# A change to a kernel

A Trainium2 kernel in raw Bass. Each change is traced through the code before it is run; then its result is given, and at the end why.

## The inputs

From the reference program:

~~~python
kernel_name = 'mk_dlrm_tower_d1_rec_r8_8ade28'
~~~

The reference program's inputs, by name, type and shape:

~~~text
r_dense_x: float32 [2048, 128]
ids: int32 [2048, 26]
tbl_0: float32 [1000, 128]
tbl_1: float32 [1000, 128]
tbl_2: float32 [1250, 128]
tbl_3: float32 [12500, 128]
tbl_4: float32 [1000, 128]
tbl_5: float32 [12500, 128]
tbl_6: float32 [125000, 128]
tbl_7: float32 [12500, 128]
tbl_8: float32 [1000, 128]
tbl_9: float32 [1000, 128]
tbl_10: float32 [12500, 128]
tbl_11: float32 [12500, 128]
tbl_12: float32 [1250, 128]
tbl_13: float32 [1000, 128]
tbl_14: float32 [1250, 128]
tbl_15: float32 [1250, 128]
tbl_16: float32 [1250, 128]
tbl_17: float32 [1000, 128]
tbl_18: float32 [1250, 128]
tbl_19: float32 [12500, 128]
tbl_20: float32 [1250, 128]
tbl_21: float32 [1000, 128]
tbl_22: float32 [1250, 128]
tbl_23: float32 [1000, 128]
tbl_24: float32 [12500, 128]
tbl_25: float32 [1250, 128]
W_top1: float32 [479, 512]
b_top1: float32 [512]
W_top2: float32 [512, 256]
b_top2: float32 [256]
W_top3: float32 [256, 1]
~~~

## The kernel

This version passes the check below.

~~~python
from contextlib import ExitStack
import numpy as np
import concourse.bass as bass
from concourse import mybir
F32 = mybir.dt.float32
F32R = mybir.dt.float32r
F16 = mybir.dt.float16
I32 = mybir.dt.int32
ALU = mybir.AluOpType
ACT = mybir.ActivationFunctionType
P = 128
BATCH = 2048
DIM = 128
TABLES = 26
NF = TABLES + 1
QUARTERS = 4
TILES = 4
QCOLS = TILES * P
HID1, HID2 = 512, 256
ONE_HOT = [0, 1, 4, 8, 9, 13]
ONE_HOT_ROWS = 1000
GATHERED = [f for f in range(TABLES) if f not in ONE_HOT]
FEATURES = ONE_HOT + GATHERED + [TABLES]
NO = len(ONE_HOT)
NG = len(GATHERED)
CHUNKS = 8
CROWS = ONE_HOT_ROWS // CHUNKS
OH_BUFS = 3 if NO % 3 == 0 else 4
DVE_AHEAD = OH_BUFS - 1
RAW_BUFS = 3
SBLK = 4
GROUPS = P // SBLK
T_UNITS = [(a, min(8, NG - a)) for a in range(0, NG, 8)]
G_UNITS = 4
G_PER_UNIT = GROUPS // G_UNITS
UNITS = len(T_UNITS) + G_UNITS
HALF_G = 2 * GROUPS
NK = (NF - 1) // 2
ZCOLS = NF + NK
IROWS = 9
PCHUNK = IROWS * NK
PCHUNKS = NF // IROWS
HALF = QCOLS // 2
MLP_USES = HID1 // P + HID2 // P + 1
Z_STORES = 16 * 2 * SBLK
LEAD = 4
DVE_UNIT = 1
def chunks_in(t):
    return list(range(NO * CHUNKS * (t - 2) // 2, NO * CHUNKS * (t - 1) // 2))
def chunks_due(n, products):
    return LEAD + products * (n - LEAD) // GROUPS
def reads(tile, u):
    act = [v for v in range(u + 1) if v != DVE_UNIT]
    dve = [v for v in range(u + 1) if v == DVE_UNIT or v >= len(T_UNITS)]
    return (UNITS - 1) * tile + len(act), (G_UNITS + 1) * tile + len(dve)
FPAD = 32
def pair_rows():
    rows = []
    for i in range(NF):
        for k in range(1, NK + 1):
            a, b = sorted((FEATURES[i], FEATURES[(i + k) % NF]))
            rows.append(a * (NF - 1) - a * (a - 1) // 2 + b - a - 1)
    return np.array(rows + list(range(len(rows), len(rows) + DIM)))
def dlrm(nc, dense_cols, ids, ids_rows, tables, w1, b1, w2, b2, w3, out):
    with ExitStack() as ctx:
        def sb(name, shape, dt=F32):
            return ctx.enter_context(nc.sbuf_tensor(name, shape, dt))
        def ps(name, shape):
            return ctx.enter_context(nc.psum_tensor(name, shape, F32))
        def sem(name):
            return ctx.enter_context(nc.semaphore(name))
        tab_hi = sb("tab_hi", [P, NO, CHUNKS, DIM], F32R)
        tab_lo = sb("tab_lo", [P, NO, CHUNKS, DIM], F32R)
        looked_up = sb("looked_up", [P, 2, NO, QCOLS])
        rows = sb("rows", [P, TILES, NG, DIM])
        ct = sb("ct", [P, 2, GROUPS, SBLK, FPAD])
        z = sb("z", [P, 2, NF, HALF_G])
        pairs = sb("pairs", [PCHUNK, PCHUNKS, QCOLS])
        dense_t = sb("dense_t", [P, BATCH])
        h1 = sb("h1", [P, HID1 // P, HALF])
        h2 = sb("h2", [P, HID2 // P, HALF])
        w1_sb = sb("w1_sb", [P, PCHUNKS + 1, HID1])
        w2_sb = sb("w2_sb", [P, HID1 // P, HID2])
        w3_sb = sb("w3_sb", [P, HID2 // P])
        b1_sb = sb("b1_sb", [P, HID1 // P])
        b2_sb = sb("b2_sb", [P, HID2 // P])
        one_hot = sb("one_hot", [CROWS, OH_BUFS, QCOLS], F32R)
        small = sb("small", [33, BATCH // 2])
        ids16 = small[0:NO, :].bitcast(F16)
        y = small[32:33, 0:HALF]
        zero = sb("zero", [P, 1])
        pick = sb("pick", [NO, NO, CROWS], F16)
        row_no_i = sb("row_no_i", [P, CHUNKS], I32)
        row_no = sb("row_no", [P, CHUNKS])
        ident = sb("ident", [P, P])
        idx = sb("idx", [P, TILES, TABLES], I32)
        raw = z[:].rearrange("p h f g -> p (h f g)")[:, 0:RAW_BUFS * CHUNKS * DIM].rearrange(
            "p (r n) -> p r n", r=RAW_BUFS)
        ids_int = ct[0:NO, 0].rearrange("p g s f -> p (g s f)")[:, 0:BATCH].bitcast(I32)
        ring = [ps(f"ring{r}", [P, 2, 512]) for r in range(2)]
        spread_ids = ps("spread_ids", [P, 512])
        table_out = ps("table_out", [P, 512])
        mlp = [ps(f"mlp{r}", [P, 512]) for r in range(2)]
        z_dram = nc.dram_tensor("z_dram", [2, NF, ZCOLS, SBLK, HALF_G], F32, kind="Internal").ap()
        idx_loaded = [sem(f"idx_loaded{t}") for t in range(TILES)]
        dense_loaded = sem("dense_loaded")
        gathered = [sem(f"gathered{t}") for t in range(TILES)]
        ids_loaded = sem("ids_loaded")
        ids_converted = sem("ids_converted")
        raw_loaded = [sem(f"raw_loaded{r}") for r in range(RAW_BUFS)]
        hi_made = sem("hi_made")
        lo_made = sem("lo_made")
        cleared = sem("cleared")
        consts_made = sem("consts_made")
        row_no_made = sem("row_no_made")
        zero_made = sem("zero_made")
        padding_made = sem("padding_made")
        weights_loaded = sem("weights_loaded")
        ids_spread = sem("ids_spread")
        one_hot_made = sem("one_hot_made")
        one_hot_used = sem("one_hot_used")
        table_read = sem("table_read")
        placed = sem("placed")
        ring_filled = sem("ring_filled")
        ring_read_act = sem("ring_read_act")
        ring_read_dve = sem("ring_read_dve")
        z_stored = [sem(f"z_stored{h}") for h in range(2)]
        pairs_loaded = [sem(f"pairs_loaded{h}") for h in range(2)]
        mlp_filled = sem("mlp_filled")
        mlp_read = sem("mlp_read")
        y_stored = sem("y_stored")
        settled = sem("settled")
        block = ctx.enter_context(nc.Block())
        def settle(eng):
            eng.sem_inc(settled, 1)
        def rows_read(q, t):
            return UNITS * (q * TILES + t) + len(T_UNITS)
        def table_rows(f):
            return tables[f].rearrange("(p c) d -> p (c d)", c=CHUNKS)
        def issued_before(n, chunks):
            return min(p for p in range(GROUPS + 1) if chunks_due(len(chunks), p) > n)
        def transposed_unit(t, u):
            first, n = T_UNITS[u]
            dst = ct[:, t % 2].rearrange("p g s f -> p f s g")[:, NO + first:NO + first + n]
            src = ring[(UNITS * t + u) % 2][:].rearrange("p b n -> p (b n)")[:, 0:n * P]
            return dst, src.rearrange("p (k s g) -> p k s g", k=n, s=SBLK)
        def gram_view(r, s):
            return ring[r][32 * s:32 * s + NF, :, 0:4 * SBLK * NF].rearrange(
                "p b (g s f) -> p b g s f", g=4, s=SBLK)[:, :, :, s, :]
        def z_view(t, gu, s):
            at = (t % 2) * GROUPS + gu * G_PER_UNIT
            return z[32 * s:32 * s + NF, t // 2, :, at:at + G_PER_UNIT].rearrange(
                "p f (b g) -> p b g f", b=2)
        @block.sync
        def _(sp):
            def regroup(q, t):
                h = t // 2
                by_act, by_dve = reads(q * TILES + t, UNITS - 1)
                sp.wait_ge(mlp_filled, MLP_USES * (2 * q + h) + 1)
                settle(sp)
                for s in range(SBLK):
                    if s == 0:
                        sp.wait_ge(ring_read_act, by_act)
                        settle(sp)
                    if s == SBLK // 2:
                        sp.wait_ge(ring_read_dve, by_dve)
                        settle(sp)
                    block = z[32 * s:32 * s + NF, h, :, :]
                    dst = z_dram[h, :, :, s, :]
                    sp.dma_start(dst[:, 0:NF, :], block).then_inc(z_stored[h], 16)
                    sp.dma_start(dst[:, NF:ZCOLS, :], block[:, 0:NK, :]).then_inc(z_stored[h], 16)
                sp.wait_ge(z_stored[h], Z_STORES * (q + 2))
                settle(sp)
                for c in range(PCHUNKS):
                    src = bass.AP(z_dram.tensor, z_dram[h, c * IROWS, c * IROWS + 1, 0, 0:1].offset,
                                  [[(ZCOLS + 1) * HALF, IROWS], [HALF, NK], [1, HALF]])
                    sp.dma_start(pairs[:, c, h * HALF:(h + 1) * HALF], src).then_inc(pairs_loaded[h], 16)
            def store_y(q, h):
                sp.wait_ge(mlp_read, MLP_USES * (2 * q + h + 1) + 1)
                settle(sp)
                dst = out[bass.ds(q * QCOLS + h * HALF, HALF), :].rearrange("(t s g) o -> o s t g", t=2, s=SBLK)
                sp.dma_start(dst, y.rearrange("o (s t g) -> o s t g", s=SBLK, t=2)).then_inc(y_stored, 16)
            sp.sem_inc(y_stored, 16)
            for h in range(2):
                sp.sem_inc(z_stored[h], Z_STORES)
            sp.dma_start(idx[:, 0, :], ids[0:P, :]).then_inc(idx_loaded[0], 16)
            sp.dma_start(ids_int, ids_rows).then_inc(ids_loaded, 16)
            for t in range(1, TILES):
                sp.dma_start(idx[:, t, :], ids[t * P:(t + 1) * P, :]).then_inc(idx_loaded[t], 16)
            for k, f in enumerate(ONE_HOT):
                if k == RAW_BUFS:
                    sp.dma_start(dense_t[:], dense_cols).then_inc(dense_loaded, 16)
                if k >= RAW_BUFS:
                    sp.wait_ge(lo_made, k - RAW_BUFS + 1)
                sp.dma_start(raw[0:CROWS, k % RAW_BUFS, :], table_rows(f)).then_inc(raw_loaded[k % RAW_BUFS], 16)
            for dst, src in (
                (w1_sb[0:PCHUNK, 0:PCHUNKS, :], w1[0:PCHUNK * PCHUNKS, :].rearrange("(c p) n -> p c n", p=PCHUNK)),
                (w1_sb[:, PCHUNKS, :], w1[PCHUNK * PCHUNKS:PCHUNK * PCHUNKS + DIM, :]),
                (w2_sb[:], w2.rearrange("(c p) n -> p c n", p=P)),
                (w3_sb[:], w3),
                (b1_sb[:], b1),
                (b2_sb[:], b2),
            ):
                sp.dma_start(dst, src).then_inc(weights_loaded, 16)
            regroup(0, 1)
            with sp.Fori(0, QUARTERS - 1) as q:
                regroup(q, TILES - 1)
                store_y(q, 0)
                regroup(q + 1, 1)
                store_y(q, 1)
            regroup(QUARTERS - 1, TILES - 1)
            store_y(QUARTERS - 1, 0)
            store_y(QUARTERS - 1, 1)
            sp.wait_ge(y_stored, 16 * (2 * QUARTERS + 1))
        @block.gpsimd
        def _(pool):
            pool.memset(ident[:], 0.0).then_inc(cleared, 1)
            pool.memset(pick[:], 0.0).then_inc(cleared, 1)
            pool.iota(row_no_i[:], [[1, CHUNKS]], base=0, channel_multiplier=CHUNKS).then_inc(consts_made, 1)
            pool.wait_ge(cleared, 2)
            pool.affine_select(out=ident[:], in_=ident[:], compare_op=ALU.not_equal, fill=1.0, base=0,
                               pattern=[[-1, P]], channel_multiplier=1).then_inc(consts_made, 1)
            pool.affine_select(out=pick[:], in_=pick[:], compare_op=ALU.not_equal, fill=1.0, base=0,
                               pattern=[[-1, NO], [0, CROWS]], channel_multiplier=1).then_inc(consts_made, 1)
            def gather(t):
                for s, f in enumerate(GATHERED):
                    pool.indirect_dma_start(
                        rows[:, t, s, :], None, tables[f],
                        bass.IndirectOffsetOnAxis(ap=idx[:, t, f:f + 1], axis=0)).then_inc(gathered[t], 16)
            for t in range(TILES):
                pool.wait_ge(idx_loaded[t], 16)
                gather(t)
            with pool.Fori(1, QUARTERS) as q:
                for t in range(TILES):
                    pool.wait_ge(ring_filled, rows_read(q - 1, t))
                    pool.wait_ge(idx_loaded[t], 16 * (q + 1))
                    settle(pool)
                    gather(t)
        @block.tensor
        def _(pe):
            def spread(q, k):
                pe.wait_ge(one_hot_made, CHUNKS * (q * NO + k))
                settle(pe)
                pe.matmul(spread_ids[0:CROWS, :], pick[:, k, :], ids16[:, bass.ds(q * QCOLS, QCOLS)],
                          start=True, stop=True).then_inc(ids_spread, 1)
            def look_up(q, k, c):
                if c == CHUNKS - 2 and k + 1 < NO:
                    spread(q, k + 1)
                pe.wait_ge(one_hot_made, CHUNKS * (q * NO + k) + c + 1)
                if c == 0:
                    pe.wait_ge(table_read, q * NO + k)
                hot = one_hot[:, (k * CHUNKS + c) % OH_BUFS, :]
                pe.matmul(table_out[:], tab_hi[0:CROWS, k, c, :], hot, start=(c == 0), stop=False)
                pe.matmul(table_out[:], tab_lo[0:CROWS, k, c, :], hot, start=False,
                          stop=(c == CHUNKS - 1)).then_inc(one_hot_used, 1)
            def ring_free(q, t, u):
                if isinstance(q, int) and q * TILES + t == 0 and u < 2:
                    return
                by_act, by_dve = reads(q * TILES + t, u - 2) if u >= 2 else reads(q * TILES + t - 1, UNITS + u - 2)
                v = (u - 2) % UNITS
                if v != DVE_UNIT:
                    pe.wait_ge(ring_read_act, by_act)
                if v == DVE_UNIT or v >= len(T_UNITS):
                    pe.wait_ge(ring_read_dve, by_dve)
            def tile(q, t, chunks=(), between=None):
                if chunks and chunks[0] == 0:
                    spread(q + 1, 0)
                pe.wait_ge(gathered[t], 16 * NG * (q + 1))
                for u, (first, n) in enumerate(T_UNITS):
                    r = (UNITS * t + u) % 2
                    ring_free(q, t, u)
                    for i in range(n):
                        mm = pe.transpose(ring[r][:, i // 4, (i % 4) * P:(i % 4 + 1) * P],
                                          rows[:, t, first + i, :], ident[:])
                    mm.then_inc(ring_filled, 1)
                done = 0
                def look_ups(due):
                    nonlocal done
                    while chunks and done < due:
                        look_up(q + 1, *divmod(chunks[done], CHUNKS))
                        done += 1
                look_ups(chunks_due(len(chunks), 0))
                if between:
                    between()
                for gu in range(G_UNITS):
                    u = len(T_UNITS) + gu
                    r = (UNITS * t + u) % 2
                    if gu == 0:
                        pe.wait_ge(placed, q * TILES + t + 1)
                        by_act, by_dve = reads(q * TILES + t, len(T_UNITS) - 1)
                        pe.wait_ge(ring_read_act, by_act)
                        pe.wait_ge(ring_read_dve, by_dve)
                    ring_free(q, t, u)
                    for i in range(G_PER_UNIT):
                        g = gu * G_PER_UNIT + i
                        left = ct[:, t % 2, g].rearrange("p s f -> p (s f)")
                        right = ct[:, t % 2, g, :, 0:NF]
                        n = SBLK * NF
                        mm = pe.matmul(ring[r][:, i // 4, (i % 4) * n:(i % 4 + 1) * n], left, right,
                                       start=True, stop=True)
                        if i == G_PER_UNIT - 1:
                            mm.then_inc(ring_filled, 1)
                        look_ups(chunks_due(len(chunks), g + 1))
            def mlp_layers(q, h):
                used = MLP_USES * (2 * q + h)
                n1, n2 = HID1 // P, HID2 // P
                def bank(j):
                    pe.wait_ge(mlp_read, used + j if h + j else MLP_USES * 2 * q + 1)
                    return mlp[(h * MLP_USES + j) % 2]
                pe.wait_ge(pairs_loaded[h], 16 * PCHUNKS * (q + 1))
                here = slice(h * HALF, (h + 1) * HALF)
                dense_half = dense_t[:, bass.ds(q * QCOLS + h * HALF, HALF)].rearrange(
                    "p (t s g) -> p s t g", t=2, s=SBLK)
                for m in range(n1):
                    acc = bank(m)
                    cols = slice(m * P, (m + 1) * P)
                    for c in range(PCHUNKS):
                        pe.matmul(acc[:, 0:HALF], w1_sb[0:PCHUNK, c, cols], pairs[:, c, here],
                                  start=(c == 0), stop=False)
                    pe.matmul(acc[:, 0:HALF], w1_sb[:, PCHUNKS, cols], dense_half,
                              start=False, stop=True).then_inc(mlp_filled, 1)
                for m in range(n2):
                    acc = bank(n1 + m)
                    for c in range(n1):
                        if m == 0:
                            pe.wait_ge(mlp_read, used + c + 2)
                        mm = pe.matmul(acc[:, 0:HALF], w2_sb[:, c, m * P:(m + 1) * P], h1[:, c, :],
                                       start=(c == 0), stop=(c == n1 - 1))
                    mm.then_inc(mlp_filled, 1)
                acc = bank(n1 + n2)
                for c in range(n2):
                    pe.wait_ge(mlp_read, used + n1 + c + 2)
                    mm = pe.matmul(acc[0:1, 0:HALF], w3_sb[:, c:c + 1], h2[:, c, :],
                                   start=(c == 0), stop=(c == n2 - 1))
                mm.then_inc(mlp_filled, 1)
            pe.sem_inc(mlp_filled, MLP_USES + 1)
            pe.wait_ge(consts_made, 3)
            pe.wait_ge(ids_converted, 1)
            spread(0, 0)
            for k in range(NO):
                pe.wait_ge(lo_made, k + 1)
                for c in range(CHUNKS):
                    look_up(0, k, c)
            pe.wait_ge(padding_made, 2)
            tile(0, 0)
            pe.wait_ge(weights_loaded, 16 * 6)
            tile(0, 1)
            with pe.Fori(0, QUARTERS - 1) as q:
                tile(q, 2, chunks_in(2))
                tile(q, 3, chunks_in(3))
                tile(q + 1, 0, between=lambda: mlp_layers(q, 0))
                tile(q + 1, 1, between=lambda: mlp_layers(q, 1))
            tile(QUARTERS - 1, 2)
            tile(QUARTERS - 1, 3)
            mlp_layers(QUARTERS - 1, 0)
            mlp_layers(QUARTERS - 1, 1)
        @block.scalar
        def _(act):
            def read_table(q, k):
                act.wait_ge(one_hot_used, CHUNKS * (q * NO + k + 1))
                settle(act)
                act.copy(looked_up[:, q % 2, k, :], table_out[:]).then_inc(table_read, 1)
            def tile(q, t, chunks=(), between=None):
                slot = ct[:, t % 2].rearrange("p g s f -> p f s g")
                last = [(k, chunks.index(k * CHUNKS + CHUNKS - 1)) for k in range(NO)
                        if k * CHUNKS + CHUNKS - 1 in chunks]
                for u in range(len(T_UNITS)):
                    if u != DVE_UNIT:
                        act.wait_ge(ring_filled, UNITS * (q * TILES + t) + u + 1)
                        act.copy(*transposed_unit(t, u)).then_inc(ring_read_act, 1)
                act.wait_ge(table_read, NO * (q + 1))
                settle(act)
                for k in range(NO):
                    act.copy(slot[:, k], looked_up[:, q % 2, k, t * P:(t + 1) * P].rearrange(
                        "p (s g) -> p s g", s=SBLK))
                act.copy(slot[:, NF - 1], dense_t[:, bass.ds((q * TILES + t) * P, P)].rearrange(
                    "p (s g) -> p s g", s=SBLK)).then_inc(placed, 1)
                if not isinstance(q, int) or q < QUARTERS - 1:
                    act.dma_start(idx[:, t, :], ids[bass.ds(((q + 1) % QUARTERS * TILES + t) * P, P), :]).then_inc(
                        idx_loaded[t], 16)
                if between:
                    between()
                for gu in range(G_UNITS):
                    u = len(T_UNITS) + gu
                    for k, n in last:
                        if issued_before(n, chunks) // G_PER_UNIT == gu:
                            read_table(q + 1, k)
                    act.wait_ge(ring_filled, UNITS * (q * TILES + t) + u + 1)
                    if gu == 0 and t % 2 == 0:
                        act.wait_ge(z_stored[t // 2], Z_STORES * (q + 1))
                    act.copy(z_view(t, gu, 0), gram_view((UNITS * t + u) % 2, 0))
                    act.copy(z_view(t, gu, 1), gram_view((UNITS * t + u) % 2, 1)).then_inc(ring_read_act, 1)
                for k, n in last:
                    if issued_before(n, chunks) == GROUPS:
                        read_table(q + 1, k)
            def mlp_layers(q, h):
                used = MLP_USES * (2 * q + h)
                n1, n2 = HID1 // P, HID2 // P
                for j in range(n1 + n2):
                    act.wait_ge(mlp_filled, used + MLP_USES + j + 2)
                    dst, bias = (h1[:, j, :], b1_sb[:, j:j + 1]) if j < n1 else (h2[:, j - n1, :],
                                                                                 b2_sb[:, j - n1:j - n1 + 1])
                    act.activation(dst, mlp[(h * MLP_USES + j) % 2][:, 0:HALF], ACT.Relu, bias=bias).then_inc(
                        mlp_read, 1)
                act.wait_ge(mlp_filled, used + 2 * MLP_USES + 1)
                act.wait_ge(y_stored, 16 * (2 * q + h + 1))
                act.copy(y, mlp[(h * MLP_USES + n1 + n2) % 2][0:1, 0:HALF]).then_inc(mlp_read, 1)
            act.sem_inc(mlp_read, 1)
            act.wait_ge(ids_loaded, 16)
            act.copy(ids16, ids_int).then_inc(ids_converted, 1)
            for k in range(NO):
                act.wait_ge(raw_loaded[k % RAW_BUFS], 16 * (k // RAW_BUFS + 1))
                act.copy(tab_hi[0:CROWS, k].rearrange("p c d -> p (c d)"), raw[0:CROWS, k % RAW_BUFS, :]).then_inc(
                    hi_made, 1)
                if k >= 1:
                    read_table(0, k - 1)
            act.wait_ge(lo_made, NO)
            act.wait_ge(zero_made, 1)
            act.copy(z[:].rearrange("p h f g -> p (h f g)"), zero[:].broadcast_to([P, 2 * NF * HALF_G])).then_inc(
                padding_made, 1)
            read_table(0, NO - 1)
            act.wait_ge(padding_made, 2)
            act.wait_ge(dense_loaded, 16)
            tile(0, 0)
            act.wait_ge(weights_loaded, 16 * 6)
            tile(0, 1)
            with act.Fori(0, QUARTERS - 1) as q:
                tile(q, 2, chunks_in(2))
                tile(q, 3, chunks_in(3))
                tile(q + 1, 0, between=lambda: mlp_layers(q, 0))
                tile(q + 1, 1, between=lambda: mlp_layers(q, 1))
            tile(QUARTERS - 1, 2)
            tile(QUARTERS - 1, 3)
            mlp_layers(QUARTERS - 1, 0)
            mlp_layers(QUARTERS - 1, 1)
            for t in range(2):
                act.wait_ge(idx_loaded[t], 16 * (QUARTERS + 1))
        @block.vector
        def _(dve):
            def compare(q, k, c):
                if c == 0:
                    dve.wait_ge(ids_spread, q * NO + k + 1)
                if not (isinstance(q, int) and q * NO + k == 0 and c < OH_BUFS):
                    dve.wait_ge(one_hot_used, CHUNKS * (q * NO + k) + c - OH_BUFS + 1)
                dve.tensor_scalar(one_hot[:, (k * CHUNKS + c) % OH_BUFS, :], spread_ids[0:CROWS, :], row_no[0:CROWS, c:c + 1],
                                  None, ALU.is_equal).then_inc(one_hot_made, 1)
            def read_unit(q, t, gu):
                u = len(T_UNITS) + gu
                dve.wait_ge(ring_filled, UNITS * (q * TILES + t) + u + 1)
                if gu == 0 and t % 2 == 0:
                    dve.wait_ge(z_stored[t // 2], Z_STORES * (q + 1))
                dve.tensor_copy(z_view(t, gu, 2), gram_view((UNITS * t + u) % 2, 2))
                dve.tensor_copy(z_view(t, gu, 3), gram_view((UNITS * t + u) % 2, 3)).then_inc(ring_read_dve, 1)
            def read_transposed(q, t):
                dve.wait_ge(ring_filled, UNITS * (q * TILES + t) + DVE_UNIT + 1)
                dve.tensor_copy(*transposed_unit(t, DVE_UNIT)).then_inc(ring_read_dve, 1)
            def tile(q, t, chunks=()):
                after = [chunks_due(len(chunks), (gu + 1) * G_PER_UNIT - 1) + 2 for gu in range(G_UNITS)]
                for n, chunk in enumerate(chunks):
                    compare(q + 1, *divmod(chunk, CHUNKS))
                    if n == DVE_AHEAD:
                        read_transposed(q, t)
                    if n in after:
                        read_unit(q, t, after.index(n))
                if not chunks:
                    read_transposed(q, t)
                for gu in range(G_UNITS):
                    if not chunks or after[gu] >= len(chunks):
                        read_unit(q, t, gu)
            dve.wait_ge(consts_made, 3)
            dve.tensor_copy(row_no[:], row_no_i[:]).then_inc(row_no_made, 1)
            dve.memset(zero[:], 0.0).then_inc(zero_made, 1)
            dve.wait_ge(row_no_made, 1)
            for k in range(NO):
                dve.wait_ge(hi_made, k + 1)
                dve.tensor_tensor(tab_lo[0:CROWS, k].rearrange("p c d -> p (c d)"), raw[0:CROWS, k % RAW_BUFS, :],
                                  tab_hi[0:CROWS, k].rearrange("p c d -> p (c d)").bitcast(F32),
                                  ALU.subtract).then_inc(lo_made, 1)
                for c in range(CHUNKS):
                    compare(0, k, c)
                if k == 0:
                    dve.wait_ge(ids_converted, 1)
                    dve.memset(ct[:, :, :, :, NF:FPAD], 0.0).then_inc(padding_made, 1)
            dve.wait_ge(padding_made, 2)
            tile(0, 0)
            tile(0, 1)
            with dve.Fori(0, QUARTERS - 1) as q:
                tile(q, 2, chunks_in(2))
                tile(q, 3, chunks_in(3))
                tile(q + 1, 0)
                tile(q + 1, 1)
            tile(QUARTERS - 1, 2)
            tile(QUARTERS - 1, 3)
def kernel(**inputs):
    import concourse.bacc as bacc
    from concourse.bass_utils import run_bass_kernel_spmd
    nc = bacc.Bacc("TRN2", target_bir_lowering=False, num_devices=1)
    ids = np.asarray(inputs["ids"])
    arrays = {name: np.asarray(inputs[name]) for name in
              ["W_top2"] + [f"tbl_{f}" for f in range(TABLES)]}
    arrays["ids"] = ids
    arrays["ids_rows"] = ids.T[ONE_HOT]
    arrays["dense_cols"] = np.asarray(inputs["r_dense_x"]).T
    arrays["W_top1"] = np.asarray(inputs["W_top1"])[pair_rows()]
    for name in ("b_top1", "b_top2", "W_top3"):
        arrays[name] = np.asarray(inputs[name]).reshape(-1, P).T
    feed, aps = {}, {}
    for name, a in arrays.items():
        a = np.ascontiguousarray(a)
        feed[f"in_{name}"] = a
        aps[name] = nc.dram_tensor(f"in_{name}", a.shape, mybir.dt.from_np(a.dtype), kind="ExternalInput").ap()
    out = nc.dram_tensor("out", (BATCH, 1), F32, kind="ExternalOutput").ap()
    dlrm(nc, aps["dense_cols"], aps["ids"], aps["ids_rows"], [aps[f"tbl_{f}"] for f in range(TABLES)],
         aps["W_top1"], aps["b_top1"], aps["W_top2"], aps["b_top2"], aps["W_top3"], out)
    return run_bass_kernel_spmd(nc, [feed], core_ids=[0]).results[0]["out"]
~~~

## The check

Each version is built for the chip and then run in the instruction-level simulator with its race detector on. The run must end, and the outputs must be finite and agree with the reference within bounds. A version can fail by a data race, a semaphore race, a deadlock, NaN or inf, wrong values, a read of memory that it has not written, or a refusal by the build. The simulator fills memory that was never written with NaN and refuses most reads of bytes that still belong to an earlier tile.

## Change 1, to the kernel above

~~~diff
--- before.py
+++ after.py
@@ -43,6 +43,8 @@
 HALF = QCOLS // 2
 MLP_USES = HID1 // P + HID2 // P + 1
 Z_STORES = 16 * 2 * SBLK
+T_AFTER = 2
+ACT_CHUNKS = [3, 7]
 LEAD = 4
 DVE_UNIT = 1
 def chunks_in(t):
@@ -89,6 +91,9 @@
         ids16 = small[0:NO, :].bitcast(F16)
         y = small[32:33, 0:HALF]
         zero = sb("zero", [P, 1])
+        one = sb("one", [P, 1])
+        minus_row = sb("minus_row", [P, CHUNKS])
+        distance = sb("distance", [CROWS, QCOLS])
         pick = sb("pick", [NO, NO, CROWS], F16)
         row_no_i = sb("row_no_i", [P, CHUNKS], I32)
         row_no = sb("row_no", [P, CHUNKS])
@@ -117,7 +122,11 @@
         padding_made = sem("padding_made")
         weights_loaded = sem("weights_loaded")
         ids_spread = sem("ids_spread")
+        ids_spread_act = sem("ids_spread_act")
         one_hot_made = sem("one_hot_made")
+        one_hot_made_act = sem("one_hot_made_act")
+        distance_made = sem("distance_made")
+        minus_row_made = sem("minus_row_made")
         one_hot_used = sem("one_hot_used")
         table_read = sem("table_read")
         placed = sem("placed")
@@ -133,6 +142,13 @@
         block = ctx.enter_context(nc.Block())
         def settle(eng):
             eng.sem_inc(settled, 1)
+        def first_quarter(q):
+            return isinstance(q, int) and q == 0
+        def made(q, k, n):
+            by_act = (k if first_quarter(q) else NO) * len(ACT_CHUNKS)
+            if first_quarter(q):
+                by_act += len([c for c in ACT_CHUNKS if c < n])
+            return CHUNKS * (q * NO + k) + n - by_act
         def rows_read(q, t):
             return UNITS * (q * TILES + t) + len(T_UNITS)
         def table_rows(f):
@@ -185,14 +201,15 @@
                 sp.sem_inc(z_stored[h], Z_STORES)
             sp.dma_start(idx[:, 0, :], ids[0:P, :]).then_inc(idx_loaded[0], 16)
             sp.dma_start(ids_int, ids_rows).then_inc(ids_loaded, 16)
-            for t in range(1, TILES):
-                sp.dma_start(idx[:, t, :], ids[t * P:(t + 1) * P, :]).then_inc(idx_loaded[t], 16)
             for k, f in enumerate(ONE_HOT):
                 if k == RAW_BUFS:
                     sp.dma_start(dense_t[:], dense_cols).then_inc(dense_loaded, 16)
                 if k >= RAW_BUFS:
                     sp.wait_ge(lo_made, k - RAW_BUFS + 1)
                 sp.dma_start(raw[0:CROWS, k % RAW_BUFS, :], table_rows(f)).then_inc(raw_loaded[k % RAW_BUFS], 16)
+                if k == 0:
+                    for t in range(1, TILES):
+                        sp.dma_start(idx[:, t, :], ids[t * P:(t + 1) * P, :]).then_inc(idx_loaded[t], 16)
             for dst, src in (
                 (w1_sb[0:PCHUNK, 0:PCHUNKS, :], w1[0:PCHUNK * PCHUNKS, :].rearrange("(c p) n -> p c n", p=PCHUNK)),
                 (w1_sb[:, PCHUNKS, :], w1[PCHUNK * PCHUNKS:PCHUNK * PCHUNKS + DIM, :]),
@@ -239,14 +256,22 @@
         @block.tensor
         def _(pe):
             def spread(q, k):
-                pe.wait_ge(one_hot_made, CHUNKS * (q * NO + k))
+                pe.wait_ge(one_hot_made, made(q, k, 0))
                 settle(pe)
                 pe.matmul(spread_ids[0:CROWS, :], pick[:, k, :], ids16[:, bass.ds(q * QCOLS, QCOLS)],
                           start=True, stop=True).then_inc(ids_spread, 1)
+                if first_quarter(q):
+                    if k >= 2:
+                        pe.wait_ge(one_hot_made_act, len(ACT_CHUNKS) * (k - 1))
+                    pe.matmul(mlp[k % 2][0:CROWS, :], pick[:, k, :], ids16[:, 0:QCOLS],
+                              start=True, stop=True).then_inc(ids_spread_act, 1)
             def look_up(q, k, c):
                 if c == CHUNKS - 2 and k + 1 < NO:
                     spread(q, k + 1)
-                pe.wait_ge(one_hot_made, CHUNKS * (q * NO + k) + c + 1)
+                if first_quarter(q) and c in ACT_CHUNKS:
+                    pe.wait_ge(one_hot_made_act, len(ACT_CHUNKS) * k + ACT_CHUNKS.index(c) + 1)
+                else:
+                    pe.wait_ge(one_hot_made, made(q, k, c + 1))
                 if c == 0:
                     pe.wait_ge(table_read, q * NO + k)
                 hot = one_hot[:, (k * CHUNKS + c) % OH_BUFS, :]
@@ -265,6 +290,9 @@
             def tile(q, t, chunks=(), between=None):
                 if chunks and chunks[0] == 0:
                     spread(q + 1, 0)
+                transposes(q, t)
+                products(q, t, chunks, between)
+            def transposes(q, t):
                 pe.wait_ge(gathered[t], 16 * NG * (q + 1))
                 for u, (first, n) in enumerate(T_UNITS):
                     r = (UNITS * t + u) % 2
@@ -273,6 +301,7 @@
                         mm = pe.transpose(ring[r][:, i // 4, (i % 4) * P:(i % 4 + 1) * P],
                                           rows[:, t, first + i, :], ident[:])
                     mm.then_inc(ring_filled, 1)
+            def products(q, t, chunks=(), between=None):
                 done = 0
                 def look_ups(due):
                     nonlocal done
@@ -341,8 +370,10 @@
                 pe.wait_ge(lo_made, k + 1)
                 for c in range(CHUNKS):
                     look_up(0, k, c)
+                if k == T_AFTER:
+                    transposes(0, 0)
             pe.wait_ge(padding_made, 2)
-            tile(0, 0)
+            products(0, 0)
             pe.wait_ge(weights_loaded, 16 * 6)
             tile(0, 1)
             with pe.Fori(0, QUARTERS - 1) as q:
@@ -360,14 +391,29 @@
                 act.wait_ge(one_hot_used, CHUNKS * (q * NO + k + 1))
                 settle(act)
                 act.copy(looked_up[:, q % 2, k, :], table_out[:]).then_inc(table_read, 1)
+            def compare(k, c):
+                n = k * len(ACT_CHUNKS) + ACT_CHUNKS.index(c)
+                act.wait_ge(ids_spread_act, k + 1)
+                if n:
+                    act.wait_ge(one_hot_made_act, n)
+                act.activation(distance[:], mlp[k % 2][0:CROWS, :], ACT.Abs, bias=minus_row[0:CROWS, c:c + 1]).then_inc(
+                    distance_made, 1)
+                act.wait_ge(distance_made, n + 1)
+                if k * CHUNKS + c >= OH_BUFS:
+                    act.wait_ge(one_hot_used, CHUNKS * k + c - OH_BUFS + 1)
+                act.activation(one_hot[:, (k * CHUNKS + c) % OH_BUFS, :], distance[:], ACT.Relu,
+                               bias=one[0:CROWS, :], scale=-1.0).then_inc(one_hot_made_act, 1)
+            def read_transposed(q, t):
+                for u in range(len(T_UNITS)):
+                    if u != DVE_UNIT:
+                        act.wait_ge(ring_filled, UNITS * (q * TILES + t) + u + 1)
+                        act.copy(*transposed_unit(t, u)).then_inc(ring_read_act, 1)
             def tile(q, t, chunks=(), between=None):
                 slot = ct[:, t % 2].rearrange("p g s f -> p f s g")
                 last = [(k, chunks.index(k * CHUNKS + CHUNKS - 1)) for k in range(NO)
                         if k * CHUNKS + CHUNKS - 1 in chunks]
-                for u in range(len(T_UNITS)):
-                    if u != DVE_UNIT:
-                        act.wait_ge(ring_filled, UNITS * (q * TILES + t) + u + 1)
-                        act.copy(*transposed_unit(t, u)).then_inc(ring_read_act, 1)
+                if not (isinstance(q, int) and q * TILES + t == 0):
+                    read_transposed(q, t)
                 act.wait_ge(table_read, NO * (q + 1))
                 settle(act)
                 for k in range(NO):
@@ -405,15 +451,26 @@
                 act.wait_ge(mlp_filled, used + 2 * MLP_USES + 1)
                 act.wait_ge(y_stored, 16 * (2 * q + h + 1))
                 act.copy(y, mlp[(h * MLP_USES + n1 + n2) % 2][0:1, 0:HALF]).then_inc(mlp_read, 1)
+            def split_high(k):
+                act.wait_ge(raw_loaded[k % RAW_BUFS], 16 * (k // RAW_BUFS + 1))
+                act.copy(tab_hi[0:CROWS, k].rearrange("p c d -> p (c d)"), raw[0:CROWS, k % RAW_BUFS, :]).then_inc(
+                    hi_made, 1)
             act.sem_inc(mlp_read, 1)
             act.wait_ge(ids_loaded, 16)
             act.copy(ids16, ids_int).then_inc(ids_converted, 1)
+            split_high(0)
+            act.wait_ge(row_no_made, 2)
+            act.activation(minus_row[:], row_no[:], ACT.Copy, scale=-1.0).then_inc(minus_row_made, 1)
+            act.wait_ge(minus_row_made, 1)
             for k in range(NO):
-                act.wait_ge(raw_loaded[k % RAW_BUFS], 16 * (k // RAW_BUFS + 1))
-                act.copy(tab_hi[0:CROWS, k].rearrange("p c d -> p (c d)"), raw[0:CROWS, k % RAW_BUFS, :]).then_inc(
-                    hi_made, 1)
                 if k >= 1:
                     read_table(0, k - 1)
+                compare(k, ACT_CHUNKS[0])
+                if k + 1 < NO:
+                    split_high(k + 1)
+                compare(k, ACT_CHUNKS[1])
+                if k == T_AFTER:
+                    read_transposed(0, 0)
             act.wait_ge(lo_made, NO)
             act.wait_ge(zero_made, 1)
             act.copy(z[:].rearrange("p h f g -> p (h f g)"), zero[:].broadcast_to([P, 2 * NF * HALF_G])).then_inc(
@@ -454,7 +511,7 @@
             def read_transposed(q, t):
                 dve.wait_ge(ring_filled, UNITS * (q * TILES + t) + DVE_UNIT + 1)
                 dve.tensor_copy(*transposed_unit(t, DVE_UNIT)).then_inc(ring_read_dve, 1)
-            def tile(q, t, chunks=()):
+            def tile(q, t, chunks=(), transposed=True):
                 after = [chunks_due(len(chunks), (gu + 1) * G_PER_UNIT - 1) + 2 for gu in range(G_UNITS)]
                 for n, chunk in enumerate(chunks):
                     compare(q + 1, *divmod(chunk, CHUNKS))
@@ -462,7 +519,7 @@
                         read_transposed(q, t)
                     if n in after:
                         read_unit(q, t, after.index(n))
-                if not chunks:
+                if transposed and not chunks:
                     read_transposed(q, t)
                 for gu in range(G_UNITS):
                     if not chunks or after[gu] >= len(chunks):
@@ -470,19 +527,23 @@
             dve.wait_ge(consts_made, 3)
             dve.tensor_copy(row_no[:], row_no_i[:]).then_inc(row_no_made, 1)
             dve.memset(zero[:], 0.0).then_inc(zero_made, 1)
-            dve.wait_ge(row_no_made, 1)
+            dve.memset(one[:], 1.0).then_inc(row_no_made, 1)
+            dve.wait_ge(row_no_made, 2)
             for k in range(NO):
                 dve.wait_ge(hi_made, k + 1)
                 dve.tensor_tensor(tab_lo[0:CROWS, k].rearrange("p c d -> p (c d)"), raw[0:CROWS, k % RAW_BUFS, :],
                                   tab_hi[0:CROWS, k].rearrange("p c d -> p (c d)").bitcast(F32),
                                   ALU.subtract).then_inc(lo_made, 1)
                 for c in range(CHUNKS):
-                    compare(0, k, c)
+                    if c not in ACT_CHUNKS:
+                        compare(0, k, c)
+                if k == T_AFTER:
+                    read_transposed(0, 0)
                 if k == 0:
                     dve.wait_ge(ids_converted, 1)
                     dve.memset(ct[:, :, :, :, NF:FPAD], 0.0).then_inc(padding_made, 1)
             dve.wait_ge(padding_made, 2)
-            tile(0, 0)
+            tile(0, 0, transposed=False)
             tile(0, 1)
             with dve.Fori(0, QUARTERS - 1) as q:
                 tile(q, 2, chunks_in(2))
~~~

### Trace

1. The hunks, in order.
   - Constants `T_AFTER = 2` and `ACT_CHUNKS = [3, 7]`.
   - SBUF tensors `one`, `minus_row`, `distance`.
   - Semaphores `ids_spread_act`, `one_hot_made_act`, `distance_made`, `minus_row_made`.
   - Helpers `first_quarter` and `made`.
   - SP: the loads of `idx` 1..3 move behind the first `raw` load.
   - PE `spread`: a second matmul into `mlp[k % 2]`. `look_up`: waits chosen by chunk.
   - PE `tile` splits into `transposes` and `products`; `transposes(0, 0)` runs after table 2.
   - ACT: `compare` (Abs then Relu), `read_transposed`, `split_high`, a reordered prologue.
   - DVE: skips chunks 3 and 7 in quarter 0, reads unit 1 of tile 0 after table 2, adds a memset of `one`.

2. SBUF, since the kernel is large. In bytes per partition:
   - `tab_hi`, `tab_lo`, `looked_up`: 24576 each, 73728. `rows` 40960 gives 114688. `ct` 32768 gives 147456. `z` 13824 gives 161280.
   - `pairs` 6144, `dense_t` 8192, `h1` 4096, `h2` 2048 give 181760.
   - `w1_sb` 8192, `w2_sb` 4096, `w3_sb`/`b1_sb`/`b2_sb` 32 give 194080.
   - `one_hot` 6144, `small` 4096, `zero` 4, `pick` 1500, row numbers 64, `ident` 512, `idx` 416 give 206816.
   - The change adds 2048 + 32 + 4, giving 208900. The Trainium skill's SBUF page puts about 208 KiB = 212992 as usable. About 3,900 bytes stay for padding of some thirty tensors, so it fits unless padding is very coarse. PSUM is unchanged: ring 4 banks, `spread_ids` 1, `table_out` 1, `mlp` 2.

3. Does `made` count only DVE's increments? In quarter 0 DVE makes chunks 0,1,2,4,5,6, six per table. For k=0, c=0: 1. For k=2, c=4: 16+5-(4+1)=16, which is 12 from two tables plus four. For k=5, c=6: 40+7-(10+1)=36, the total of the quarter. `spread(0, k)` waits 6k. In the loop `q + 1` is not an int, so `by_act` is 12: for quarter 1, k=0, n=0, 48-12=36, and each later chunk adds one. The counts are exact.

4. Are the `one_hot` slots safe with two writers? Chunk 3 goes to slot 0, and ACT waits `one_hot_used` >= 1, so PE has read chunk 0, itself awaited from DVE. Chunk 6 reuses slot 0: DVE waits 6-3+1=4, so PE has consumed ACT's chunk 3, for which PE waited `one_hot_made_act` >= 1. Chunk 7, slot 1, waits 5. Middle, k=2 chunk 3: number 19, slot 1, waits 17, reader of chunk 16. Last, chunk 47: slot 2, waits 45. In quarter 1, chunk 48 waits 46. Each overwrite has its reader's increment.

5. Who guards `mlp[k % 2]`? k=0 and 1 take fresh banks with `start=True`. For k=2, PE waits `len(ACT_CHUNKS) * (k - 1)` = 2, both compares of table 0; for k=5 it waits 8, the compares of table 3. Each Relu increment follows a wait on its Abs by `distance_made`, so the PSUM read is finished. PE writes the other bank while ACT reads. Then `mlp_layers(0, 0)` finds `mlp_read` already 1 from `act.sem_inc(mlp_read, 1)`. Could it overwrite a compare still reading? PE's `look_up(0, 5, 7)` earlier waits `one_hot_made_act` >= 12, so every compare is over.

6. `distance` and the constants. The next Abs overwrites `distance` only after `one_hot_made_act` >= n, the previous Relu; Relu waits `distance_made` >= n+1. `row_no_made` reaches 2 only when both the `row_no` copy and the `one` memset have completed, both on DVE. ACT waits for 2, writes `minus_row`, and waits `minus_row_made`. All three have writers before readers, and each new semaphore has one incrementing engine.

7. Values and legality. `row_no` is 8p+c, matching `"(p c) d -> p (c d)"`. Ids below 1000 are exact in fp16, and the matmul by `pick` selects one row. relu(1-|id-row|) is 1 at equality and 0 at any other integer. ACT may read PSUM fp32; the non-zero biases are `[125, 1]` SBUF operands, and `Copy` uses only a scale. ACT already writes F32R in the copy to `tab_hi`. The Trainium skill lists abs, relu and copy among the fillers of every table set.

8. Does the prologue deadlock? ACT for table k: `read_table(0, k-1)`, chunk 3, `split_high(k+1)`, chunk 7.
   - k=0: chunk 3 needs `spread(0, 0)` (PE waits only constants and ids) and PE's use of chunk 0, which needs `lo_made` 1; `split_high(0)` comes earlier.
   - PE at chunk 6 runs `spread(0, 1)`, needing DVE's chunk 6, which needs 4 uses; chunks 0..5 are already used. Chunk 7 needs 5.
   - k=2: `read_table(0, 1)` needs 16 uses, PE's last being fed by chunk 7 of table 1. PE's chunk 16 needs `table_read` 2 and `lo_made` 3, whose `split_high(2)` ran in the k=1 trip.
   - k=5: no further split or spread; chunk 7 needs use 45. SP's fourth raw load waits `lo_made` 1, with two tables still in flight. No cycle forms.

9. The hoisted transposes. After table 2, PE waits `gathered[0]` >= 320; the pool's gather needs only `idx` 0, loaded first. Units 0 and 1 fill ring 0 and ring 1 freely; unit 2 waits `ring_read_act` >= 1. ACT reaches `read_transposed(0, 0)` after chunk 7 of table 2, copies unit 0, then unit 2 at `ring_filled` 3. DVE copies unit 1 at 2 before table 3, whose high part was already made. PE spread table 3 before chunk 7, so nothing waits backwards. The counters still end at 2 for ACT and 1 for DVE, which `products(0, 0)` expects.

10. `ct` is written earlier now: does it hit `ids_int`, which lies in `ct[0:NO, 0]`? ACT's own copy to `ids16` has finished, because `ring_filled` comes from PE after `ids_converted`; DVE waited `ids_converted` at k=0. The padding memset covers only features 27..31, disjoint from features 6..25. `raw` aliases `z`, not `ct`, and the zero fill of `z` still waits `lo_made` 6.

11. The remaining pieces. Moved `idx` loads keep their semaphores, and the pool waits on each. `products` owns `done`, so `nonlocal` binds. DVE's `tile(0, 0, transposed=False)` omits only the early copy; ACT's test omits only tile 0. Later tiles are unaltered.

12. Forecast: a pass is expected. The riskiest new access is the borrowing of the MLP banks, and `pe.wait_ge(one_hot_made_act, len(ACT_CHUNKS) * (k - 1))` together with the wait for 12 at the last chunk closes it. What remains is padding in SBUF and builder rules not printed.

Verdict before the run: it passes the check (chance of passing: 86 in 100).

### Result

The version passed the check.

## Why change 1 passed

A near version deadlocked:

~~~text
DeadlockException: Deadlock detected!
simulate(): machine quiescent with 35 timeline(s) still parked — deadlock:
  core 0 I-2195: parked on SemWait { wait: SyncWait { sync_type: semaphore, id: 128, ant_name: Some("one_hot_used"), wait_mode: sem_ge_imm, wait_value: Some(9), wait_reg: None }, receive_overhead_ns: 8 }
  core 0 I-2962: parked on SemWait { wait: SyncWait { sync_type: semaphore, id: 128, ant_name: Some("one_hot_used"), wait_mode: sem_ge_imm, wait_value: Some(10), wait_reg: None }, receive_overhead_ns: 7 }
[cut]
~~~

From that version to this one:

~~~diff
--- before.py
+++ after.py
@@ -464,9 +464,9 @@
             act.wait_ge(minus_row_made, 1)
             for k in range(NO):
+                if k >= 1:
+                    read_table(0, k - 1)
                 compare(k, ACT_CHUNKS[0])
                 if k + 1 < NO:
                     split_high(k + 1)
-                if k >= 1:
-                    read_table(0, k - 1)
                 compare(k, ACT_CHUNKS[1])
                 if k == T_AFTER:
~~~

The place most easily broken is the order inside ACT's table loop. For k=1, `compare(1, 3)` waits `one_hot_used` >= 8+3-3+1 = 9, so PE must have finished chunk 8, the first of table 1. But `look_up` holds that chunk: at `c == 0` it runs `pe.wait_ge(table_read, q * NO + k)`, here 1. Only ACT's `read_table(0, 0)` supplies that increment, and it needs just 8 uses. In the passing version `read_table(0, k - 1)` precedes `compare(k, ACT_CHUNKS[0])`, so table 0 is drained first, PE restarts and use 9 follows.

The near version placed `read_table` after the compare and `split_high`. ACT then waits for use 9 while PE waits for ACT. The message shows the ACT side: I-2195 parked on `one_hot_used` 9 is ACT's compare of chunk 11, the only wait in the code for 9, and I-2962 parked on 10 is DVE's chunk 12 (8+4-3+1). The count stays at 8. No PE wait is among the lines shown; that PE stands on `table_read` follows from the code.

The rule comes from the code: one engine's waits run in program order, so an increment behind a wait cannot feed that wait. The message confirms the stop.

The trace in hindsight. Step 8 decided it: it lists ACT's order with `read_table(0, k-1)` first and notes that PE's chunk 16 needs `table_read` 2. It does not say outright that the reverse order would close a cycle, and step 12 names the MLP banks as the riskiest access, while the near run shows how fragile this order is. The SBUF total, 208900 of about 212,800 bytes, recounts correctly, but step 2 left padding open; the pass settles that the build finds the space. It also settles that the builder accepts the new activations. Nothing here was run on a chip.

To carry over. When an engine that drains an accumulator also takes over producing its inputs, check that the drain of table k-1 is issued before any wait that needs a use from table k.
